# A change to a kernel

A Trainium2 kernel in raw Bass. Each change is traced through the code before it is run; then its result is given, and at the end why.

## The inputs

From the reference program:

~~~python
kernel_name = 'mk_decoder_preln_d2_seqx_r4_f83c89'
~~~

The reference program's inputs, by name, type and shape:

~~~text
x: float32 [16, 256, 256]
ctx_1024: float32 [16, 77, 256]
L0_attn_Wq_w: float32 [256, 256]
L0_attn_Wq_b: float32 [256]
L0_attn_Wk_w: float32 [256, 256]
L0_attn_Wk_b: float32 [256]
L0_attn_Wv_w: float32 [256, 256]
L0_attn_Wv_b: float32 [256]
L0_attn_convq_w: float32 [256, 256, 3]
L0_attn_convq_b: float32 [256]
L0_attn_convk_w: float32 [256, 256, 3]
L0_attn_convk_b: float32 [256]
L0_attn_qproj_w: float32 [256, 512]
L0_attn_qproj_b: float32 [256]
L0_attn_kproj_w: float32 [256, 512]
L0_attn_kproj_b: float32 [256]
L0_attn_tau1_w: float32 [512, 1, 3]
L0_attn_tau1_b: float32 [512]
L0_attn_tau2_w: float32 [16, 512, 1]
L0_attn_tau2_b: float32 [16]
L0_attn_del1_w: float32 [512, 1, 3]
L0_attn_del1_b: float32 [512]
L0_attn_del2_w: float32 [16, 512, 1]
L0_attn_del2_b: float32 [16]
L0_attn_out_w: float32 [256, 256]
L0_attn_out_b: float32 [256]
L0_xattn_Wq: float32 [256, 256]
L0_xattn_bq: float32 [256]
L0_xattn_Wk: float32 [256, 256]
L0_xattn_bk: float32 [256]
L0_xattn_Wv: float32 [256, 256]
L0_xattn_bv: float32 [256]
L0_xattn_Wp: float32 [256, 256]
L0_xattn_bp: float32 [256]
L0_ffn_W_router: float32 [8, 256]
L0_ffn_b_router: float32 [8]
L0_ffn_experts_inter: float32 [8, 256, 1024]
L0_ffn_experts_out: float32 [8, 1024, 256]
L1_attn_Wq: float32 [256, 256]
L1_attn_Wk: float32 [256, 256]
L1_attn_Wv: float32 [256, 256]
L1_attn_Wo: float32 [256, 256]
L1_xattn_w_cq: float32 [256]
L1_xattn_b_cq: float32 []
L1_xattn_w_c: float32 [256]
L1_xattn_b_c: float32 []
L1_xattn_w_q: float32 [256]
L1_xattn_b_q: float32 []
L1_xattn_W_l: float32 [256, 1024]
L1_xattn_b_l: float32 [256]
L1_ffn_gate_query: float32 [16, 256]
L1_ffn_log_temp: float32 []
L1_ffn_w1: float32 [16, 256, 1024]
L1_ffn_b1: float32 [16, 1024]
L1_ffn_w2: float32 [16, 1024, 256]
L1_ffn_b2: float32 [16, 256]
~~~

## The kernel

This version passes the check below. Parts that the changes do not touch are left out, as marked.

~~~python
from contextlib import ExitStack
import numpy as np
import concourse.bass as bass
from concourse import mybir
F32 = mybir.dt.float32
F16 = mybir.dt.float16
BF16 = mybir.dt.bfloat16
U32 = mybir.dt.uint32
ALU = mybir.AluOpType
ACT = mybir.ActivationFunctionType
AX = mybir.AxisListType
P = 128
B, S, D = 16, 256, 256
NT = S // P
TILES = B * NT
# ... lines 16 to 39 left out
class Order:
    def __init__(self, eng, sem):
        self.eng, self.sem, self.n = eng, sem, 0
    def step(self, ins):
        ins.then_inc(self.sem, 1)
        self.n += 1
        return self.n
    def wait(self, n=None):
        n = self.n if n is None else n
        if n:
            self.eng.wait_ge(self.sem, n)
    def restart(self):
        self.wait()
        self.eng.sem_clear(self.sem)
        self.n = 0
# ... lines 55 to 63 left out
        self.before, self.now = before, now
        self.after = None if now is None else now + 1
# ... lines 66 to 71 left out
def in_parities(eng, body, n=B // 2):
    body(0, Turn(0, 1), None, True)
    with eng.Fori(0, n // 2 - 1) as k:
        one, two, three = (eng.snap(k * 2 + m) for m in (1, 2, 3))
        body(1, Turn(one, two), Turn(eng.snap(k * 2), one), True)
        body(0, Turn(two, three), Turn(one, two), True)
    body(1, Turn(n - 1, n), Turn(n - 2, n - 1), False)
    return Turn(n - 1, n)
def stagger(eng, twins, front, half):
    def both(this, after, w_before):
# ... lines 82 to 86 left out
    both(first, second, None)
    with eng.Fori(1, B // 2 - 1) as i:
        this = Turn(i, eng.snap(i + 1))
        both(this, Turn(this.now, eng.snap(i + 2)), Turn(i - 1, i))
    both(last, None, Turn(last.before - 1, last.before))
    half(twins[1], last, None, None, last)
def stagger_ahead(eng, twins, front, half):
    def both(this, after, w_before):
# ... lines 95 to 99 left out
    both(first, second, None)
    with eng.Fori(1, B // 2 - 1) as i:
        this = Turn(i, eng.snap(i + 1))
        both(this, Turn(this.now, eng.snap(i + 2)), Turn(i - 1, i))
    both(last, None, Turn(last.before - 1, last.before))
# ... lines 105 to 108 left out
def split_product(pe, out, left, right, first, last):
    for n, (a, b) in enumerate(((0, 0), (0, 1), (1, 0))):
        mm = pe.matmul(out, left[a], right[b], start=first and n == 0, stop=last and n == 2)
    return mm
def keep_busy(pe, mem, bank, n):
    for _ in range(n):
        pe.matmul(bank.rearrange("p (r c) -> p r c", c=P), mem.ident16[:, :],
                  mem.ident16[:, :].unsqueeze(1).to_broadcast([P, 4, P]), start=True, stop=True)
def tiles(t, n=NT):
    return t.rearrange("p (n w) -> p n w", n=n)
def const_table():
    i = np.arange(P)
    c = {}
    c["ident"] = np.eye(P)
# ... lines 123 to 139 left out
    c["expert_base"] = np.tile(np.arange(E0) * CAP0, (P, TILES))
    c["expert_number"] = np.tile(np.arange(E0), (P, TILES))
    c["count"] = np.tile(i, (P, 1))
# ... lines 143 to 167 left out
def attention_weights(nc, mem, dram):
    with ExitStack() as ctx:
        sig = Signals(nc, ctx)
        raw = ctx.enter_context(nc.sbuf_tensor("fold_raw", [P, WA_COLS], F32))
        mid = ctx.enter_context(nc.sbuf_tensor("fold_mid", [P, 2 * KT * TAPS * D], F32))
        lb = ctx.enter_context(nc.sbuf_tensor("fold_lb", [P, 2 * KT * 3 * P], F32))
        cb = ctx.enter_context(nc.sbuf_tensor("fold_cb", [P, 2 * KT * P], F32))
# ... lines 175 to 180 stand in the diff
            return raw[:, a:z]
        mid_v = mid[:, :].rearrange("p (s h k o) -> p s h k o", s=2, h=KT, k=TAPS)
        lb_v = lb[:, :].rearrange("p (s h v t) -> p s h v t", s=2, h=KT, v=3)
        cb_v = cb[:, :].rearrange("p (s h t) -> p s h t", s=2, h=KT)
        taps = mem.const("taps").rearrange("p (v t) -> p v t", v=3)
# ... lines 186 to 188 left out
        with nc.Block() as block:
            @block.scalar
            def _(act):
                m = 0
                for s, (side, fold, bias) in enumerate(sides):
                    for k in range(TAPS):
                        for jh in range(KT):
                            act.wait_ge(sig["fold_made"], m + 1)
                            act.activation(part(fold[0], jh, k), banks[m % 4][:, 0:D], ACT.Copy
                                           ).then_inc(sig["fold_high"], 1)
# ... lines 199 to 204 stand in the diff
                sp.dma_start(mem.consts[:, :], dram["consts"]).then_inc(sig["small_loaded"], 16)
                sp.dma_start(mem.cols[:, :], dram["cols"]).then_inc(sig["small_loaded"], 16)
                sp.dma_start(mem.bias[:, :], dram["bias"].broadcast_to([P, BIAS_COLS])).then_inc(sig["small_loaded"], 16)
                sp.dma_start(raw[:, WA_COLS // 2:], dram["wa"][:, WA_COLS // 2:]).then_inc(sig["k_loaded"], 16)
# ... lines 209 to 213 left out
            def _(pe):
                n = 0
                for s, (side, fold, bias) in enumerate(sides):
# ... lines 217 to 231 left out
                for s, (side, fold, bias) in enumerate(sides):
# ... lines 233 to 244 left out
                for s, (side, fold, bias) in enumerate(sides):
# ... lines 246 to 252 left out
                                          start=k == 0 and ih == 0, stop=False)
                        for mh in range(KT):
                            mm = pe.matmul(out, cb_v[:, s, mh, :], tail[:, mh, :], start=False, stop=mh == KT - 1)
                        mm.then_inc(sig["bias_made"], 1)
# ... lines 257 to 264 stand in the diff
                    head = tiles(w(side + "_head"), KT)
                    for k in range(TAPS):
                        for ih in range(KT):
                            dve.wait_ge(sig["mid_made"], n + 1)
# ... lines 269 to 285 left out
                for s, (side, fold, bias) in enumerate(sides):
                    for k in range(TAPS):
                        for jh in range(KT):
                            high, low = (part(f, jh, k) for f in fold)
                            dve.wait_ge(sig["fold_high"], m + 1)
# ... lines 291 to 319 stand in the diff
                        dve.tensor_tensor(tiles(bias[:, :])[:, t, :], banks[4 + 2 * s + t][:, 0:D],
                                          mem.row("a_" + side), ALU.add)
            @block.gpsimd
            def _(pool):
                pool.wait_ge(sig["small_loaded"], 48)
                pool.tensor_copy(mem.ident16[:, :], mem.const("ident"))
# ... lines 326 to 341 left out
def variance(dve, order, stats, mean, var, tmp):
    st = stats[:, :].rearrange("p (t s) -> p t s", s=6)
    a, b, c = tmp[:3]
    dve.tensor_tensor(a, st[:, :, 1], st[:, :, 4], ALU.add)
    dve.tensor_tensor(b, st[:, :, 1], st[:, :, 4], ALU.subtract)
    order.step(dve.tensor_tensor(c, st[:, :, 2], st[:, :, 5], ALU.add))
    order.wait()
    order.step(dve.tensor_scalar(mean, a, 0.5, None, ALU.mult))
    order.wait()
    order.step(dve.tensor_tensor(a, b, b, ALU.mult))
    order.wait()
# ... lines 353 to 377 stand in the diff
        ins = dve.tensor_scalar(tiles(out)[:, t, :], mem.x[:, bass.ds(b * W2 + t * D, D)],
                                mem.mean[:, col], mem.rstd[:, col], ALU.subtract, ALU.mult)
    return ins
def transpose_entry(pe, mem, out, src):
    for h in range(KT):
        for t in range(NT):
            ins = pe.transpose(out[:, (h * NT + t) * P:(h * NT + t + 1) * P],
                               tiles(src)[:, t, h * P:(h + 1) * P], mem.const("ident"))
    return ins
def residual_add(dve, mem, b, now, ready, update, updated):
# ... lines 388 to 391 left out
    for t in range(NT):
        dve.bn_stats(mem.stats[:, bass.ds((b * NT + t) * 6, 6)], mem.x[:, bass.ds(b * W2 + t * D, D)])
# ... lines 394 to 397 left out
        ins = pe.transpose(o[:, c * P:(c + 1) * P], v[:, t, c, :], mem.ident16[:, :])
    return ins
def first_attention(nc, mem):
    with ExitStack() as ctx:
        sig = Signals(nc, ctx)
        folds = [[t[:, :].rearrange("p (h k o) -> p h k o", h=KT, k=TAPS) for t in parts]
                 for parts in (mem.fold_q, mem.fold_k)]
# ... lines 405 to 416 left out
        for p in range(2):
            def sb(name, cols, dt=F32):
                return ctx.enter_context(nc.sbuf_tensor(f"a_{name}{p}", [P, cols], dt))
# ... lines 420 to 449 left out
        with nc.Block() as block:
            @block.tensor
            def _(pe):
                def bias(out, n):
                    return pe.matmul(out, mem.ones[:, :], mem.bias_parts[:, n * D:(n + 1) * D], start=False, stop=True)
# ... lines 455 to 459 left out
                def project_v(u, i):
                    pe.wait_ge(u["x_parts_ready"], i.now)
                    pe.wait_ge(u["x_updated"], i.before)
                    for t in range(NT):
# ... lines 464 to 467 left out
                        mm = bias(u.high[:, t * D:(t + 1) * D], 0)
# ... lines 469 to 494 left out
                def sum_tau_delta(u, i):
                    pe.wait_ge(u["td_parts_ready"], i.now)
                    for t in range(NT):
                        for s in range(2):
                            mm = pe.matmul(u.low[:, (t * 2 + s) * H:(t * 2 + s + 1) * H],
                                           u.td_parts[:, s * S + t * P:s * S + (t + 1) * P], mem.const("quarters"),
# ... lines 501 to 510 left out
                def rows(u, i, s, before):
# ... lines 512 to 515 left out
                    elif s == 1 and before:
                        pe.wait_ge(other(u)["exp_done"], before.count(8, 8))
                    elif s >= 2:
# ... lines 519 to 530 left out
                def columns_of_scores(u, i, w, j, w_before, c):
# ... lines 532 to 537 left out
                    elif c == 1:
# ... lines 539 to 663 left out
            def _(act):
                def norm(u, i):
                    act.wait_ge(u["td_made"], i.before)
                    for t in range(NT):
                        col = bass.ds((i.before * 2 + u.p) * NT + t, 1)
                        ins = act.activation(tiles(u.xn[:, :])[:, t, :],
                                             mem.x[:, bass.ds((i.before * 2 + u.p) * W2 + t * D, D)], ACT.Identity,
                                             bias=mem.shift[:, col], scale=mem.rstd[:, col])
# ... lines 672 to 693 left out
                def exp_td(u, i):
                    act.wait_ge(u["td_logits"], i.now)
                    act.activation(u.td[:, :], u.td[:, :], ACT.Exp, scale=-1.0).then_inc(u["td_exp"], 1)
# ... lines 697 to 953 left out
def divide_by_sums(dve, u, now, order, o_bank, rec, on, floor=None):
# ... lines 955 to 965 left out
        ins = dve.tensor_tensor(tiles(on[:, :])[:, t, :].rearrange("p (h d) -> p h d", d=DH), o[:, :, 0:DH],
                                r.unsqueeze(2).to_broadcast([P, H, DH]), ALU.mult)
    ins.then_inc(u["on_ready"], 1)
def cross_attention(nc, mem, dram):
    with ExitStack() as ctx:
        sig = Signals(nc, ctx)
# ... lines 972 to 980 left out
        bias_parts, ones = (ctx.enter_context(nc.sbuf_tensor("b_" + n, [P, w], BF16))
                            for n, w in (("bias_parts", 4 * D), ("ones", P)))
        thirds = [ctx.enter_context(nc.sbuf_tensor(f"b_third{k}", [P, 4 * D], BF16)) for k in range(3)]
        left = ctx.enter_context(nc.sbuf_tensor("b_left", [P, 4 * D], F32))
        twins = []
        for p in range(2):
            def sb(name, cols, dt=F32):
                return ctx.enter_context(nc.sbuf_tensor(f"b_{name}{p}", [P, cols], dt))
# ... lines 989 to 1001 left out
        with nc.Block() as block:
# ... lines 1003 to 1010 left out
            def _(pe):
                def bias(out, name, rows=P):
# ... lines 1013 to 1018 left out
                def project_kv(u, i):
# ... lines 1020 to 1024 left out
                    bias(out, "x_kv", CTX).then_inc(u["kv_projected"], 1)
# ... lines 1026 to 1103 left out
            def _(act):
                act.preload_act_table(ACT.Exp)
                def norm(u, i):
                    act.wait_ge(u["xn_transposed"], i.before)
                    for t in range(NT):
                        col = bass.ds(i.before * 2 * NT + (u.p * NT + t), 1)
                        ins = act.activation(tiles(u.xn[:, :])[:, t, :],
                                             mem.x[:, bass.ds(i.before * 2 * W2 + (u.p * W2 + t * D), D)], ACT.Identity,
                                             bias=mem.shift[:, col], scale=mem.rstd[:, col])
# ... lines 1113 to 1200 left out
            def _(dve):
                order = Order(dve, sig["dve_step"])
                def split_bias(a, z):
                    here = mem.const("ident")
                    one, two, three = (t[:, a:z] for t in thirds)
                    rows, rest, parts = bias_rows[:, a:z], left[:, a:z], bias_parts[:, a:z]
                    order.step(dve.tensor_copy(one, rows))
                    order.wait()
                    order.step(dve.tensor_tensor(rest, rows, one, ALU.subtract))
                    order.wait()
                    order.step(dve.tensor_copy(two, rest))
                    order.wait()
                    dve.tensor_tensor(three, rest, two, ALU.subtract)
                    order.step(dve.tensor_scalar(parts, one, here[:, 0:1], None, ALU.mult))
                    for k, third in ((1, two), (2, three)):
                        order.wait()
                        ins = dve.scalar_tensor_tensor(out=parts, in0=third, scalar=here[:, k:k + 1], in1=parts,
                                                       op0=ALU.mult, op1=ALU.add)
                        if k == 1:
                            order.step(ins)
                    ins.then_inc(sig["bias_split"], 1)
# ... lines 1222 to 1261 left out
                def divide(u, i):
# ... lines 1263 to 1267 left out
                    for t in range(NT):
                        ins = dve.tensor_tensor(
                            u.o[:, t * D:(t + 1) * D].rearrange("p (h a d) -> p h a d", h=KT, d=DH),
                            u.weigh_bank[t][:, :, 0:P].rearrange("p h (a d) -> p h a d", d=DH),
                            u.rec_v[:, t, :, 0:8].unsqueeze(3).to_broadcast([P, KT, 8, DH]), ALU.mult)
# ... lines 1273 to 1281 left out
                def statistics(u, i):
                    dve.wait_ge(u["x_added"], i.now)
                    for t in range(NT):
                        at = value(dve, i.before * 2 + u.p) * NT + t
                        dve.bn_stats(mem.stats[:, bass.ds(at * 6, 6)], mem.x[:, bass.ds(at * D, D)])
                def front(w, j, v):
                    split_bias(0, 3 * D)
                    for u in twins:
                        dve.memset(u.v_v[:, :, P:NX], 1.0)
                        dve.tensor_copy(u.kv_v[:, :, NX:NW],
                                        mem.const("head_block")[:, P:NX].unsqueeze(1).to_broadcast([P, KT, 8]))
# ... lines 1293 to 1298 left out
                    split_bias(3 * D, 4 * D)
                    mask(w, j)
                    order.restart()
                def half(u, i, w, j, w_before, v):
# ... lines 1303 to 1318 left out
                    statistics(u, i)
# ... lines 1320 to 1322 left out
def routed_experts(nc, mem, dram):
    with ExitStack() as ctx:
        token = ctx.enter_context(nc.sbuf_tensor("c_token", [P, E0 * CAP0 // P], U32))
        with ExitStack() as early:
            logits = early.enter_context(nc.sbuf_tensor("c_logits", [P, TILES * E0], F32))
# ... lines 1328 to 1332 left out
class EntryLogits:
    R = 4
    def __init__(self, nc, mem, dram, name, xn, ctx, weights, experts, stored):
        def sb(n, cols):
            return ctx.enter_context(nc.sbuf_tensor(f"{name}_{n}", [P, cols], F32))
        self.mem, self.dram, self.experts, self.stored = mem, dram, experts, stored
        self.sig = Signals(nc, ctx)
# ... lines 1340 to 1348 left out
    def tensor(self, pe):
        sig, bank = self.sig, self.mem.banks
# ... lines 1351 to 1367 left out
        def turn_back(g):
# ... lines 1369 to 1371 left out
            for t in range(NT):
                mm = pe.transpose(bank[6 + g % 2][:, t * P:(t + 1) * P], self.by_expert[g % 2][:, t * P:(t + 1) * P],
                                  self.mem.const("ident"))
# ... lines 1375 to 1384 left out
        sig = self.sig
# ... lines 1386 to 1392 left out
        sig, mem, bank = self.sig, self.mem, self.mem.banks
# ... lines 1394 to 1418 left out
def router_logits(nc, mem, dram, xn, logits, stored):
    with ExitStack() as ctx:
        work = EntryLogits(nc, mem, dram, "c", xn, ctx, tiles(mem.w("router"), KT), E0, stored)
        by_entry = logits[:, :].rearrange("q (b t e) -> q b t e", t=NT, e=E0)
        with nc.Block() as block:
# ... lines 1424 to 1433 left out
            def _(dve):
                def finish(g, turned):
                    for t in range(NT):
                        ins = dve.tensor_tensor(by_entry[:, g * work.R:(g + 1) * work.R, t, :], turned[:, :, t, :],
                                                mem.row("router").unsqueeze(1).to_broadcast([P, work.R, E0]), ALU.add)
                    return ins
                work.vector(dve, finish)
def choose_experts(nc, mem, logits, token, stored):
    with ExitStack() as ctx:
        sig = Signals(nc, ctx)
        NE = TILES * E0
        def sb(name, cols):
            return ctx.enter_context(nc.sbuf_tensor("c_" + name, [P, cols], F32))
        w, cand, rest = sb("w", NE), sb("cand", NE), sb("rest", NE)
        sel = [sb(f"sel{k}", NE) for k in range(2)]
# ... lines 1449 to 1455 stand in the diff
        ST = E0 * CAP0 // P
# ... lines 1457 to 1462 stand in the diff
        def wide(t):
            return t[:, :].unsqueeze(2).to_broadcast([P, TILES, E0])
        number, base = mem.const("expert_number"), mem.const("expert_base")
        ap_v = [t[:, :].rearrange("p (t c) -> p t c", c=P) for t in at_place]
        it_v = [t[:, :].rearrange("p (t s c) -> p t s c", s=2, c=ST) for t in in_tile]
        with nc.Block() as block:
            @block.sync
            def _(sp):
                sp.wait_ge(stored, 16 * B)
            @block.scalar
# ... lines 1473 to 1478 stand in the diff
                pe.matmul(bank[0][:, 0:NE], mem.const("before"), chosen[:, :], start=True, stop=True)
                pe.matmul(bank[1][:, 0:NE], mem.const("taps")[:, 0:P], chosen[:, :], start=True,
# ... lines 1481 to 1486 stand in the diff
                mm.then_inc(sig["found"], 1)
            @block.vector
            def _(dve):
                order = Order(dve, sig["dve_step"])
# ... lines 1491 to 1497 stand in the diff
                do(dve.tensor_reduce(red[:, :], v(w), AX.X, ALU.add))
                do(dve.reciprocal(red[:, :], red[:, :]))
                do(dve.tensor_tensor(v(w), v(w), wide(red), ALU.mult))
                src = w
                for k in range(2):
                    do(dve.tensor_reduce(val[k][:, :], v(src), AX.X, ALU.max))
                    do(dve.tensor_tensor(v(cand), v(src), wide(val[k]), ALU.is_equal))
                    do(dve.scalar_tensor_tensor(out=cand[:, :], in0=cand[:, :], scalar=-64.0, in1=number, op0=ALU.mult,
                                                op1=ALU.add))
                    do(dve.tensor_reduce(red[:, :], v(cand), AX.X, ALU.min))
                    do(dve.tensor_tensor(v(sel[k]), v(cand), wide(red), ALU.is_equal))
                    if k == 0:
                        do(dve.scalar_tensor_tensor(out=rest[:, :], in0=sel[0][:, :], scalar=-2.0, in1=w[:, :],
                                                    op0=ALU.mult, op1=ALU.add))
                        src = rest
                do(dve.tensor_tensor(chosen[:, :], sel[0][:, :], sel[1][:, :], ALU.add))
                do(dve.scalar_tensor_tensor(out=chosen[:, :], in0=w[:, :], scalar=0.0, in1=chosen[:, :], op0=ALU.is_gt,
# ... lines 1515 to 1517 left out
                do(dve.tensor_copy(total[:, :], bank[1][:, 0:NE]))
                for e in range(E0):
                    ins = dve.tensor_tensor_scan(v(upto)[:, :, e], mem.const("taps")[:, 0:TILES], v(total)[:, :, e], 0.0,
                                                 ALU.mult, ALU.add)
                do(ins)
                do(dve.tensor_tensor(upto[:, :], upto[:, :], total[:, :], ALU.subtract))
                do(dve.tensor_tensor(pos[:, :], bank[0][:, 0:NE], upto[:, :], ALU.add))
                do(dve.scalar_tensor_tensor(out=keep[:, :], in0=pos[:, :], scalar=float(CAP0), in1=chosen[:, :],
                                            op0=ALU.is_lt, op1=ALU.mult))
                do(dve.tensor_tensor(pos[:, :], pos[:, :], base, ALU.add))
                for k in range(2):
                    do(dve.tensor_tensor(prod[:, :], sel[k][:, :], keep[:, :], ALU.mult))
                    do(dve.tensor_reduce(kept[:, :], v(prod), AX.X, ALU.add))
                    do(dve.tensor_tensor(prod[:, :], prod[:, :], pos[:, :], ALU.mult))
                    do(dve.tensor_reduce(slot[:, :], v(prod), AX.X, ALU.add))
# ... lines 1533 to 1546 stand in the diff
                    do(dve.tensor_scalar(it_v[k][:, :, 1, :], it_v[k][:, :, 0, :], mem.const("partition"), None, ALU.mult))
                    dve.tensor_tensor(it_v[k][:, :, 0, :], it_v[k][:, :, 0, :],
                                      count16[:, 0:TILES].unsqueeze(2).to_broadcast([P, TILES, ST]), ALU.mult
                                      ).then_inc(sig["one_hot"], 1)
                    dve.wait_ge(sig["one_hot"], k + 1)
                dve.wait_ge(sig["found"], 1)
                do(dve.tensor_copy(found[:, :], bank[2][:, 0:2 * ST]))
                do(dve.scalar_tensor_tensor(out=found[:, 0:ST], in0=found[:, 0:ST], scalar=float(P),
# ... lines 1555 to 1562 left out
def expert_blocks(nc, mem, dram, token):
# ... lines 1564 to 1566 left out
    with ExitStack() as ctx:
        sig = Signals(nc, ctx)
        def sb(name, cols, dt=F32):
            return ctx.enter_context(nc.sbuf_tensor("c_" + name, [P, cols], dt))
# ... lines 1571 to 1579 left out
        w1_v, xt_v = ([tiles(t[:, :], KT) for t in parts] for parts in (w1, xt))
        hid_v = [tiles(t[:, :], IT) for t in hid]
        w2_v = [[tiles(t[:, :], IT) for t in parts] for parts in w2]
        with nc.Block() as block:
# ... lines 1584 to 1607 left out
            def _(pe):
                def turn_slots(e, first):
                    pe.wait_ge(sig["gathered"], e.count(16 * CT, 16 * CT))
                    for k, (bk, h, at, n) in enumerate(TURNED):
                        if not first:
                            pe.wait_ge(sig["h_hi"], e.count(NH, k - 3) if k < 3 else e.before * NH)
                        for c in range(n):
                            ct = at + c
                            mm = pe.transpose(bank[bk][:, c * P:(c + 1) * P],
                                              xg[:, ct * D + h * P:ct * D + (h + 1) * P], mem.const("ident"))
# ... lines 1618 to 1647 left out
            def _(act):
                act.preload_act_table(ACT.Relu)
# ... lines 1650 to 1660 left out
                def expert(p, e, more):
                    act.wait_ge(sig["y_made"], e.count(CT, 0))
                    for n in range(NH):
# ... lines 1664 to 1667 left out
                        act.activation(h32[n % 4][:, :], src, ACT.Relu)
                        act.activation(hid_v[0][:, it, c * HALF:(c + 1) * HALF], src, ACT.Relu).then_inc(sig["h_hi"], 1)
# ... lines 1670 to 1736 left out
def linear_attention(nc, mem, dram):
    with ExitStack() as ctx:
        sig = Signals(nc, ctx)
# ... lines 1740 to 1751 left out
        one, eps = (ctx.enter_context(nc.sbuf_tensor("d_" + n, [P, 1], F32)) for n in ("one", "eps"))
        twins = []
        for p in range(2):
            def sb(name, cols, dt=F32):
                return ctx.enter_context(nc.sbuf_tensor(f"d_{name}{p}", [P, cols], dt))
# ... lines 1757 to 1764 left out
            u.stats, u.moments = sb("stats", NT * 6), sb("moments", NT * 2)
# ... lines 1766 to 1785 left out
        with nc.Block() as block:
            @block.tensor
            def _(pe):
# ... lines 1789 to 1843 left out
                def multiply_first(u, i):
# ... lines 1845 to 1848 left out
                    for c in range(4):
                        one, two = (product(u, 0, p, c) for p in range(2))
                    one.then_inc(u["multiplied0"], 1)
# ... lines 1852 to 1951 left out
            def _(act):
                act.preload_act_table_set("natural_log_exp_and_others")
                act.activation(w_half[0], w_in, ACT.Copy).then_inc(sig["w_high_made"], 1)
                def inverse_deviation(u, i):
                    act.wait_ge(u["var_ready"], i.now)
                    act.activation(u.log_var[:, :], u.var, ACT.Ln, bias=eps[:, :]).then_inc(u["log_ready"], 1)
                    act.wait_ge(u["log_ready"], i.now)
                    act.activation(u.rstd[:, :], u.log_var[:, :], ACT.Exp, scale=-0.5).then_inc(u["rstd_ready"], 1)
                def norm(u, i):
                    act.wait_ge(u["norm_ready"], i.now)
                    for t in range(NT):
                        ins = act.activation(tiles(u.xn[:, :])[:, t, :],
                                             mem.x[:, bass.ds((i.before * 2 + u.p) * W2 + t * D, D)], ACT.Identity,
                                             bias=u.shift[:, t:t + 1], scale=u.rstd[:, t:t + 1])
# ... lines 1966 to 1995 left out
                def mask(u, i, s):
# ... lines 1997 to 1999 left out
                    act.activation(prods[s][:, 4 * P:8 * P], u.ring_bank[1], ACT.Relu).then_inc(u["masked1"], 1)
# ... lines 2001 to 2107 left out
            def _(dve):
                order = Order(dve, sig["dve_step"])
                dve.tensor_copy(ident_b[:, :], mem.const("ident"))
# ... lines 2111 to 2130 left out
                def scales(u, i):
# ... lines 2132 to 2140 left out
                    ins.then_inc(u["var_ready"], 1)
                def shift(u, i):
# ... lines 2143 to 2171 left out
                def take_first_keys(u, i):
                    dve.wait_ge(u["kv_made"], i.now)
                    dve.tensor_tensor(u.kv_v, tiles(u.high, KT), mem.const("head_block32").unsqueeze(1)
                                      .to_broadcast([P, KT, 2 * P]), ALU.mult).then_inc(u["kv_ready"], 1)
# ... lines 2176 to 2257 left out
def coattention(nc, mem, dram):
    with ExitStack() as ctx:
        sig = Signals(nc, ctx)
# ... lines 2261 to 2269 left out
        for p in range(2):
            def sb(name, cols, dt=F32):
                return ctx.enter_context(nc.sbuf_tensor(f"e_{name}{p}", [P, cols], dt))
# ... lines 2273 to 2293 left out
        with nc.Block() as block:
# ... lines 2295 to 2396 left out
            def _(act):
                act.preload_act_table(ACT.Exp)
                def norm(q, i, done):
                    for u in twins:
                        act.wait_ge(u["q2c_made"], done)
                        for t in range(NT):
                            col = bass.ds(i.before * 2 * NT + (u.p * NT + t), 1)
                            ins = act.activation(tiles(u.xn[q][:, :])[:, t, :],
                                                 mem.x[:, bass.ds(i.before * 2 * W2 + (u.p * W2 + t * D), D)], ACT.Identity,
                                                 bias=mem.shift[:, col], scale=mem.rstd[:, col])
# ... lines 2407 to 2461 left out
            def _(dve):
# ... lines 2463 to 2486 left out
                def pair(q, i, ago, more):
# ... lines 2488 to 2507 left out
                    for u in twins:
# ... lines 2509 to 2511 left out
                        dve.reciprocal(u.e_sum[0:1, :], u.e_sum[0:1, :]).then_inc(u["e_sum_ready"], 1)
# ... lines 2513 to 2542 left out
GROUPS, EB = 2, B // 2
def sinkhorn_experts(nc, mem, dram, out):
    with ExitStack() as ctx:
        def sb(name, cols, dt=F32, c=ctx):
            return c.enter_context(nc.sbuf_tensor("f_" + name, [P, cols], dt))
# ... lines 2548 to 2558 left out
def gate_logits(nc, mem, dram, xn, out, logits, stored):
    with ExitStack() as ctx:
        sig = Signals(nc, ctx)
# ... lines 2562 to 2564 left out
        with nc.Block() as block:
            @block.sync
            def _(sp):
                work.sync(sp)
                sp.dma_start(out.rearrange("(t p) d -> p t d", p=P), tiles(mem.x[:, :], TILES)).then_inc(stored, 16)
# ... lines 2570 to 2577 left out
            def _(dve):
                def finish(g, turned):
                    if g == 0:
                        dve.wait_ge(sig["temp_ready"], 1)
                        dve.reciprocal(inv_temp[:, :], inv_temp[:, :]).then_inc(sig["inv_temp_ready"], 1)
# ... lines 2583 to 2586 left out
def sinkhorn(nc, mem, logits, affinity):
    STEPS, N = 6, EB * NT
    with ExitStack() as ctx:
        sig = Signals(nc, ctx)
        def sb(name, cols):
            return [ctx.enter_context(nc.sbuf_tensor(f"f_{name}{g}", [P, cols], F32)) for g in range(GROUPS)]
# ... lines 2593 to 2675 left out
def choose_tokens(nc, mem, affinity, rows, gates, stored):
    with ExitStack() as ctx:
        sig = Signals(nc, ctx)
        def sb(name, cols, dt=F32):
            return ctx.enter_context(nc.sbuf_tensor("f_" + name, [P, cols], dt))
        best, where = sb("best", GROUPS * CAP1), sb("where", GROUPS * CAP1, U32)
        token, left = sb("token", GROUPS * CAP1), sb("left", GROUPS * S)
        bank = mem.banks
        with nc.Block() as block:
# ... lines 2685 to 2688 left out
            def _(pe):
                pe.wait_ge(sig["best_ready"], 1)
                pe.transpose(bank[1][:, 0:P], best[:, :], mem.const("ident")).then_inc(sig["gates_made"], 1)
                pe.wait_ge(sig["token_ready"], 1)
                pe.transpose(bank[2][:, 0:P], token[:, :], mem.const("ident")).then_inc(sig["rows_made"], 1)
# ... lines 2694 to 2723 left out
def gated_experts(nc, mem, dram, out, rows, gates):
# ... lines 2725 to 2727 left out
    with ExitStack() as ctx:
        sig = Signals(nc, ctx)
        def sb(name, cols, dt=F32):
            return ctx.enter_context(nc.sbuf_tensor("f_" + name, [P, cols], dt))
# ... lines 2732 to 2745 left out
        with nc.Block() as block:
# ... lines 2747 to 2802 left out
            def _(act):
# ... lines 2804 to 2816 left out
                def expert(p, e, more):
                    act.wait_ge(sig["y_made"], e.count(CT, 0))
                    act.wait_ge(sig["w1_loaded"], e.count(32, 32))
                    for n in range(NH):
                        it, c = divmod(n, 2)
                        src, bias = bank[2 * c + it % 2], b1[p][:, it:it + 1]
                        act.wait_ge(sig["h_made"], e.count(NH, n + 1))
                        act.wait_ge(sig["h_lo"], e.count(NH, max(n - 3, 0)))
                        act.activation(h32[n % 4][:, :], src, ACT.Gelu_apprx_tanh, bias=bias).then_inc(sig["h_full"], 1)
                        act.activation(hid_v[0][:, it, c * HALF:(c + 1) * HALF], src, ACT.Gelu_apprx_tanh, bias=bias
# ... lines 2827 to 2924 left out
class Memory:
    def __init__(self, nc, ctx):
        def sb(name, cols, dt=F32):
            return ctx.enter_context(nc.sbuf_tensor(name, [P, cols], dt))
        self.x = sb("x", TILES * D)
        self.stats = sb("stats", TILES * 6)
        self.mean, self.rstd, self.shift = (sb(n, TILES) for n in ("mean", "rstd", "shift"))
        self.consts = sb("consts", CONST_COLS)
        self.cols = sb("cols", COL_COLS)
        self.bias = sb("bias", BIAS_COLS)
        self.wb = sb("wb", WB_COLS)
        self.ident16 = sb("ident16", P, F16)
        self.sig = Signals(nc, ctx)
# ... lines 2938 to 2940 left out
    def attention(self, nc, ctx):
        def sb(name, cols, dt=F32):
            return ctx.enter_context(nc.sbuf_tensor(name, [P, cols], dt))
# ... lines 2944 to 2947 left out
        self.bias_parts, self.ones = sb("bias_parts", 2 * D, BF16), sb("ones", P, BF16)
        self.x_pad = [sb(f"x_pad{p}", KT * (S + 2)) for p in range(2)]
    def stacks(self, nc, ctx):
        def sb(name, cols, dt=F32):
            return ctx.enter_context(nc.sbuf_tensor(name, [P, cols], dt))
        self.slot = [sb(f"slot{k}", TILES, U32) for k in range(2)]
        self.choice_weight = [sb(f"choice_weight{k}", TILES) for k in range(2)]
# ... lines 2955 to 2957 left out
    def const(self, name):
        a, z = CONST_AT[name]
        return self.consts[:, a:z]
    def row(self, name):
        a, z = BIAS_AT[name]
        return self.bias[:, a:z]
# ... lines 2964 to 2966 left out
def decoder(nc, dram, out):
    with ExitStack() as ctx:
        mem = Memory(nc, ctx)
        dram["slots_out"] = nc.dram_tensor("slots_out", (E0 * CAP0, D), F32).ap()
        dram["tokens"] = nc.dram_tensor("tokens", (B * S, D), F32).ap()
        with ExitStack() as stacks:
            mem.stacks(nc, stacks)
            with ExitStack() as attn:
# ... lines 2975 to 2981 stand in the diff
            cross_attention(nc, mem, dram)
            clear_signals(nc)
            norm_scales(nc, mem, "c")
# ... lines 2985 to 2988 left out
        norm_scales(nc, mem, "e")
        coattention(nc, mem, dram)
        clear_signals(nc)
        norm_scales(nc, mem, "f")
# ... lines 2993 to 2996 left out
def packed(order, parts):
    out = np.concatenate([parts[n] for n in order], 1)
    return np.ascontiguousarray(out, np.float32)
def lay_out(i):
# ... lines 3001 to 3038 left out
    return {
        "x": i["x"].reshape(TILES, P, D).transpose(1, 0, 2).reshape(P, TILES * D),
        "wa": packed(WA_AT, wa), "wb": packed(WB_AT, wb), "consts": packed(CONST_AT, CONSTS),
        "cols": packed(COL_AT, cols),
        "bias": packed(BIAS_AT, {k: v.reshape(1, -1) for k, v in rows.items()}),
# ... lines 3044 to 3063 left out
~~~

## The check

Each version is built for the chip and then run in the instruction-level simulator with its race detector on. The run must end, and the outputs must be finite and agree with the reference within bounds. A version can fail by a data race, a semaphore race, a deadlock, NaN or inf, wrong values, a read of memory that it has not written, or a refusal by the build. The simulator fills memory that was never written with NaN and refuses most reads of bytes that still belong to an earlier tile.

## Change 1, to the kernel above

~~~diff
--- before.py
+++ after.py
@@ -175,6 +175,7 @@
         thirds = [ctx.enter_context(nc.sbuf_tensor(f"fold_third{k}", [P, 2 * D], BF16)) for k in range(3)]
         left = ctx.enter_context(nc.sbuf_tensor("fold_left", [P, 2 * D], F32))
         banks = mem.banks
+        tmp = [ctx.enter_context(nc.sbuf_tensor(f"fold_tmp{k}", [P, TILES], F32)) for k in range(4)]
         first = WB_AT["x_q"][0]
         def w(name):
             a, z = WA_AT[name]
@@ -199,6 +200,7 @@
                             m += 1
                 act.wait_ge(sig["wb_loaded"], 16)
                 act.activation(mem.w_v[0][:, :], mem.w("a_v"), ACT.Copy).then_inc(sig["w_v_high"], 1)
+                standard_deviation(act, sig, tmp)
             @block.sync
             def _(sp):
                 sp.dma_start(raw[:, 0:WA_COLS // 2], dram["wa"][:, 0:WA_COLS // 2]).then_inc(sig["q_loaded"], 16)
@@ -257,8 +259,25 @@
             @block.vector
             def _(dve):
                 FOLDS = 2 * TAPS * KT
+                order = Order(dve, sig["dve_step"])
+                both, parts, here = mem.bias[:, 0:2 * D], mem.bias_parts[:, :], mem.const("ident")
                 def statistics(t):
-                    dve.bn_stats(mem.stats[:, t * 6:(t + 1) * 6], mem.x[:, t * D:(t + 1) * D])
+                    return dve.bn_stats(mem.stats[:, t * 6:(t + 1) * 6], mem.x[:, t * D:(t + 1) * D])
+                def split_bias(n):
+                    if n == 0:
+                        ins = dve.tensor_copy(thirds[0][:, :], both)
+                    elif n == 1:
+                        ins = dve.tensor_tensor(left[:, :], both, thirds[0][:, :], ALU.subtract)
+                    elif n == 2:
+                        ins = dve.tensor_copy(thirds[1][:, :], left[:, :])
+                    elif n == 3:
+                        dve.tensor_tensor(thirds[2][:, :], left[:, :], thirds[1][:, :], ALU.subtract)
+                        ins = dve.tensor_scalar(parts, thirds[0][:, :], here[:, 0:1], None, ALU.mult)
+                    else:
+                        ins = dve.scalar_tensor_tensor(out=parts, in0=thirds[n - 3][:, :], scalar=here[:, n - 3:n - 2],
+                                                       in1=parts, op0=ALU.mult, op1=ALU.add)
+                    order.step(ins)
+                    order.wait()
                 n = 0
                 for s, (side, fold, bias) in enumerate(sides):
                     dve.wait_ge(sig[side + "_loaded"], 16)
@@ -291,29 +310,20 @@
                             dve.tensor_tensor(low, banks[m % 4][:, 0:D], high, ALU.subtract
                                               ).then_inc(sig["fold_copied"], 1)
                             m += 1
+                            if m <= 6:
+                                split_bias(m - 1)
                             if m == FOLDS // 2:
                                 dve.wait_ge(sig["x_loaded"], 16)
                             if m >= FOLDS // 2:
                                 for t in range(4):
                                     statistics(4 * (m - FOLDS // 2) + t)
                 for t in range(4 * (FOLDS // 2 + 1), TILES):
-                    statistics(t)
+                    ins = statistics(t)
+                order.step(ins)
                 dve.wait_ge(sig["w_v_high"], 1)
                 dve.tensor_tensor(mem.w_v[1][:, :], mem.w("a_v"), mem.w_v[0][:, :], ALU.subtract)
-                order = Order(dve, sig["dve_step"])
-                both, parts, here = mem.bias[:, 0:2 * D], mem.bias_parts[:, :], mem.const("ident")
-                order.step(dve.tensor_copy(thirds[0][:, :], both))
                 order.wait()
-                order.step(dve.tensor_tensor(left[:, :], both, thirds[0][:, :], ALU.subtract))
-                order.wait()
-                order.step(dve.tensor_copy(thirds[1][:, :], left[:, :]))
-                order.wait()
-                dve.tensor_tensor(thirds[2][:, :], left[:, :], thirds[1][:, :], ALU.subtract)
-                order.step(dve.tensor_scalar(parts, thirds[0][:, :], here[:, 0:1], None, ALU.mult))
-                for k in (1, 2):
-                    order.wait()
-                    order.step(dve.scalar_tensor_tensor(out=parts, in0=thirds[k][:, :], scalar=here[:, k:k + 1],
-                                                        in1=parts, op0=ALU.mult, op1=ALU.add))
+                mean_scales(dve, order, sig, mem, tmp)
                 for s, (side, fold, bias) in enumerate(sides):
                     for t in range(NT):
                         dve.wait_ge(sig["bias_made"], 2 * s + t + 1)
@@ -353,25 +363,28 @@
     order.step(dve.tensor_scalar(a, a, 0.25, LN_EPS, ALU.mult, ALU.add))
     order.wait()
     return dve.scalar_tensor_tensor(out=var, in0=c, scalar=1.0 / D, in1=a, op0=ALU.mult, op1=ALU.add)
+def mean_scales(dve, order, sig, mem, tmp):
+    a, b, c, std = (t[:, :] for t in tmp)
+    variance(dve, order, mem.stats, mem.mean[:, :], b, (a, b, c)).then_inc(sig["var_ready"], 1)
+    dve.wait_ge(sig["std_ready"], 1)
+    order.step(dve.reciprocal(mem.rstd[:, :], std))
+    order.wait()
+    dve.scalar_tensor_tensor(out=mem.shift[:, :], in0=mem.mean[:, :], scalar=-1.0, in1=mem.rstd[:, :],
+                             op0=ALU.mult, op1=ALU.mult)
+def standard_deviation(act, sig, tmp):
+    act.wait_ge(sig["var_ready"], 1)
+    act.activation(tmp[3][:, :], tmp[1][:, :], ACT.Sqrt).then_inc(sig["std_ready"], 1)
 def norm_scales(nc, mem, name):
     with ExitStack() as ctx:
         sig = Signals(nc, ctx)
-        tmp = ctx.enter_context(nc.sbuf_tensor(name + "_ln_tmp", [P, 4 * TILES], F32))
-        a, b, c, std = (tmp[:, i * TILES:(i + 1) * TILES] for i in range(4))
+        tmp = [ctx.enter_context(nc.sbuf_tensor(f"{name}_ln_tmp{k}", [P, TILES], F32)) for k in range(4)]
         with nc.Block() as block:
             @block.vector
             def _(dve):
-                order = Order(dve, sig["ln_step"])
-                variance(dve, order, mem.stats, mem.mean[:, :], b, (a, b, c)).then_inc(sig["var_ready"], 1)
-                dve.wait_ge(sig["std_ready"], 1)
-                order.step(dve.reciprocal(mem.rstd[:, :], std))
-                order.wait()
-                dve.scalar_tensor_tensor(out=mem.shift[:, :], in0=mem.mean[:, :], scalar=-1.0, in1=mem.rstd[:, :],
-                                         op0=ALU.mult, op1=ALU.mult)
+                mean_scales(dve, Order(dve, sig["ln_step"]), sig, mem, tmp)
             @block.scalar
             def _(act):
-                act.wait_ge(sig["var_ready"], 1)
-                act.activation(std, b, ACT.Sqrt).then_inc(sig["std_ready"], 1)
+                standard_deviation(act, sig, tmp)
 def normalize(dve, mem, b, out):
     for t in range(NT):
         col = bass.ds(b * NT + t, 1)
@@ -1449,7 +1462,7 @@
         chosen, total, upto, pos, keep, prod = (sb(n, NE) for n in ("chosen", "total", "upto", "pos", "keep", "prod"))
         red = sb("red", TILES)
         val = [sb(f"val{k}", TILES) for k in range(2)]
-        kept, slot, tile = (sb(n, TILES) for n in ("kept", "slot", "tile"))
+        kept, slot, tile, place = (sb(n, TILES) for n in ("kept", "slot", "tile", "place32"))
         place16, tile16 = (ctx.enter_context(nc.sbuf_tensor("c_" + n, [P, TILES], F16)) for n in ("place", "tile16"))
         count16 = ctx.enter_context(nc.sbuf_tensor("c_count", [P, P], F16))
         ints = ctx.enter_context(nc.sbuf_tensor("c_ints", [P, TILES], U32))
@@ -1457,6 +1470,7 @@
         at_place = [ctx.enter_context(nc.sbuf_tensor(f"c_at_place{k}", [P, TILES * P], F16)) for k in range(2)]
         in_tile = [ctx.enter_context(nc.sbuf_tensor(f"c_in_tile{k}", [P, TILES * 2 * ST], F16)) for k in range(2)]
         found = sb("found", 2 * ST)
+        neg_place, one = sb("neg_place", TILES), sb("one", 1)
         bank = mem.banks
         def v(t):
             return t[:, :].rearrange("p (t e) -> p t e", e=E0)
@@ -1473,6 +1487,14 @@
             def _(act):
                 act.wait_ge(sig["shifted"], 1)
                 act.activation(w[:, :], w[:, :], ACT.Exp).then_inc(sig["exp_done"], 1)
+                act.wait_ge(sig["count_ready"], 1)
+                act.wait_ge(sig["place_ready"], 1)
+                for t in range(TILES):
+                    ins = act.activation(ap_v[0][:, t, :], count16[:, :], ACT.Square, bias=neg_place[:, t:t + 1])
+                ins.then_inc(sig["squared"], 1)
+                act.wait_ge(sig["squared"], 1)
+                act.activation(at_place[0][:, :], at_place[0][:, :], ACT.Relu, bias=one[:, :], scale=-1.0
+                               ).then_inc(sig["first_places"], 1)
             @block.tensor
             def _(pe):
                 pe.wait_ge(sig["chosen_ready"], 1)
@@ -1481,6 +1503,8 @@
                           stop=True).then_inc(sig["counted"], 1)
                 for k in range(2):
                     pe.wait_ge(sig["one_hot"], k + 1)
+                    if k == 0:
+                        pe.wait_ge(sig["first_places"], 1)
                     for t in range(TILES):
                         mm = pe.matmul(bank[2][:, 0:2 * ST], ap_v[k][:, t, :], it_v[k][:, t, :, :],
                                        start=k == 0 and t == 0, stop=k == 1 and t == TILES - 1)
@@ -1491,7 +1515,8 @@
                 def do(ins):
                     order.step(ins)
                     order.wait()
-                dve.tensor_copy(count16[:, :], mem.const("count"))
+                dve.memset(one[:, :], 1.0)
+                dve.tensor_copy(count16[:, :], mem.const("count")).then_inc(sig["count_ready"], 1)
                 do(dve.tensor_reduce(red[:, :], v(logits), AX.X, ALU.max))
                 dve.tensor_tensor(v(w), v(logits), wide(red), ALU.subtract).then_inc(sig["shifted"], 1)
                 dve.wait_ge(sig["exp_done"], 1)
@@ -1533,14 +1558,20 @@
                     do(dve.tensor_tensor(mem.choice_weight[k][:, :], val[k][:, :], kept[:, :], ALU.mult))
                     do(dve.tensor_copy(mem.slot[k][:, :], slot[:, :]))
                     do(dve.tensor_scalar(ints[:, :], mem.slot[k][:, :], 127, None, ALU.bitwise_and))
-                    do(dve.tensor_copy(place16[:, :], ints[:, :]))
+                    if k == 0:
+                        do(dve.tensor_copy(place[:, :], ints[:, :]))
+                        dve.tensor_scalar(neg_place[:, :], place[:, :], -1.0, None, ALU.mult
+                                          ).then_inc(sig["place_ready"], 1)
+                    else:
+                        do(dve.tensor_copy(place16[:, :], ints[:, :]))
                     do(dve.tensor_scalar(ints[:, :], mem.slot[k][:, :], 7, None, ALU.logical_shift_right))
                     do(dve.tensor_copy(tile[:, :], ints[:, :]))
                     do(dve.scalar_tensor_tensor(out=tile[:, :], in0=tile[:, :], scalar=1.0, in1=kept[:, :], op0=ALU.add,
                                                 op1=ALU.mult))
                     do(dve.tensor_scalar(tile16[:, :], tile[:, :], -1.0, None, ALU.add))
-                    dve.tensor_tensor(ap_v[k], count16[:, :].unsqueeze(1).to_broadcast([P, TILES, P]),
-                                      place16[:, :].unsqueeze(2).to_broadcast([P, TILES, P]), ALU.is_equal)
+                    if k == 1:
+                        dve.tensor_tensor(ap_v[k], count16[:, :].unsqueeze(1).to_broadcast([P, TILES, P]),
+                                          place16[:, :].unsqueeze(2).to_broadcast([P, TILES, P]), ALU.is_equal)
                     do(dve.tensor_tensor(it_v[k][:, :, 0, :],
                                          count16[:, 0:ST].unsqueeze(1).to_broadcast([P, TILES, ST]),
                                          tile16[:, :].unsqueeze(2).to_broadcast([P, TILES, ST]), ALU.is_equal))
@@ -2975,7 +3006,6 @@
                 mem.attention(nc, attn)
                 attention_weights(nc, mem, dram)
                 clear_signals(nc)
-                norm_scales(nc, mem, "a")
                 first_attention(nc, mem)
             clear_signals(nc)
             norm_scales(nc, mem, "b")
~~~

### Trace

1. Hunks in order.
- attention_weights: `tmp`, four F32 tensors [P, TILES], TILES = 16*2 = 32, so 128 bytes each per partition.
- ACT: `standard_deviation(act, sig, tmp)` appended after the `w_v_high` activation.
- DVE: `order` moved to the top, `split_bias(n)` defined, `statistics` returns its instruction.
- DVE fold loop: `split_bias(m - 1)` for m = 1..6; the last statistics instruction is stepped; the old split is removed; `mean_scales` is called.
- `mean_scales` and `standard_deviation` factored out; `norm_scales` uses four tensors.
- choose_experts: `place`, `neg_place`, `one`; ACT builds `at_place[0]` by Square and Relu; PE waits `first_places`; DVE skips is_equal for k = 0.
- decoder: `norm_scales(nc, mem, "a")` removed.

2. Split order. The six calls n = 0..5 write thirds[0], left, thirds[1], thirds[2] with parts, then parts for thirds[1] and thirds[2]. For n = 4, `thirds[n - 3]` is thirds[1] with `here[:, 1:2]`; for n = 5, thirds[2] with `here[:, 2:3]`. The old code used k = 1, 2: the same. At n = 3, thirds[2] is written without its own step, but the `order.step` is on the next DVE instruction; DVE is strict FIFO, and the later step's wait follows that second instruction's completion. The removed code had the same pair. FOLDS = 2*TAPS*KT with KT = 2 and TAPS = 3 (x_pad S + 2) is 12, so m reaches 6.

3. Are `mem.bias` and `mem.const("ident")` loaded before m = 1? They come by the SP DMAs incrementing `small_loaded` to 48. DVE's own wait on it lies in left-out lines if anywhere. Transitively: m = 1 follows `dve.wait_ge(sig["fold_high"], m + 1)`, ACT waits `fold_made`, which PE produces using operands. `taps = mem.const("taps")`, from the same consts DMA, feeds `lb_v`/`cb_v`, presumably built on DVE before its own fold loop; the wait for consts must precede that. `mem.consts` is incremented by 16 of a semaphore shared by three DMAs, so a sound wait on it is for 48, as the Pool line `pool.wait_ge(sig["small_loaded"], 48)` does. The exact DVE line is left out; the printed lines show no break.

4. Does the in-loop `order.wait()` deadlock? It waits on DVE's own finished instruction; no other engine is involved. At m = 1, step count n = 1, wait 1. Closed by `step` and `wait` using the same counter. `dve_step` is created in this function's Signals; the old code also named it, so no new clash appears.

5. Statistics. m >= 6 emits t = 4*(m-6)..+3. m = 6 gives 0..3, m = 12 gives 24..27, and `range(4 * (FOLDS // 2 + 1), TILES)` = range(28, 32) gives 28..31. All 32 tiles are covered. `ins` is therefore bound; order.n becomes 7. Then the w_v subtract is issued, then `order.wait()` waits for 7. Completion of the last bn_stats on the DVE queue covers earlier ones, in-order on that engine. `variance` then reads stats safely.

6. `variance` and `mean_scales` with tmp. `a, b, c, std` are tmp[0..3]; variance gets var = b and tmp = (a, b, c). Inside: a sum, b difference; c; wait; mean; wait; a = b*b; wait; lines partly left out, then a scaled, wait, and var = c/D + a written to b. Old code passed the same aliasing. `then_inc(var_ready)`; ACT waits 1, reads tmp[1] = b, writes tmp[3] = std, increments std_ready; DVE waits 1 and reciprocates std. Buffers match.

7. Deadlock between ACT and DVE? ACT reaches `standard_deviation` after `w_v_high`. DVE waits `w_v_high` 1 before mean_scales. ACT then waits var_ready, DVE provides it with no further ACT need. After that DVE waits `bias_made`, from PE. PE's bias products depend on thirds-independent fold inputs and are not held by ACT's last instruction. No cycle appears. The name `var_ready` could clash only within attention_weights' own Signals; the printed parts do not use it.

8. Who reads `bias_parts`, `rstd`, `shift` next? first_attention reads `mem.bias_parts`, `mem.shift`, `mem.rstd` after the Block ends and `clear_signals(nc)`. The removed norm_scales had its own Signals and its own Block; first_attention's sig is fresh after the clear that precedes it. Before, norm_scales "a" came between the clear and first_attention with no clear after it, so removal leaves fewer pending names. The last `shift` write carries no increment, as in the removed block, and the Block end separates it from the next Block.

9. Later additions to bias: `dve.tensor_tensor(tiles(bias[:, :])[:, t, :], ..., mem.row("a_" + side), ...)` reads mem.bias, which the split only reads. `both = mem.bias[:, 0:2 * D]` was the same slice before. Does anything write `mem.bias` earlier? No printed line does.

10. Space: tmp adds 512 bytes beside the fold buffers. The total cannot be formed from the print. In choose_experts, place and neg_place add 256 bytes and one 4 bytes; small growth.

11. choose_experts, ACT. `ap_v[0][:, t, :]` = (count + neg_place[t])^2. `bias=neg_place[:, t:t + 1]` is [P,1] F32, legal. count is 0..127, exact in F16; place is slot & 127, 0..127. Square reaches 127^2 = 16129, under the F16 limit of 65504; rounding keeps nonzero values >= 1, and zero exact. Relu(1 - sq) is 1 at zero, 0 elsewhere: the one-hot. Square's budget is 1 ULP, so a square of 1 may be off by an ULP in fp32, which rounds to 1 in F16. The result agrees with is_equal.

12. Ordering there. `count_ready` guards count16 and also the earlier `memset` of `one` by FIFO. `place_ready` is on neg_place's write. neg_place reads `place`, written by a `do`, so waited. ACT waits `squared` 1 on the last of 32 before the in-place Relu; strict FIFO covers the rest. Race on `one`: memset precedes the count copy on DVE with completion signalled by the later copy; in-order completion covers it, and place_ready comes much later still.

13. DVE reuse. After neg_place at k = 0 without a wait, the next do writes ints from slot, not place. At k = 1, `place` is not rewritten; place16 is, and it is no longer read by k = 0. `count16` is only read. neg_place is written once. No WAR remains. `place32` versus "place" names differ: place16 is named "c_place", the new one "c_place32", both distinct.

14. PE: k = 0 waits `one_hot` 1 and `first_places` 1. At k = 1 `one_hot` 2, incremented by the in_tile multiply after the DVE is_equal on ap_v[1], earlier in FIFO with waited steps between. ACT never waits on anything that PE raises after its wait on `first_places`, or on later DVE, so no cycle. DVE's wait on `found` is met by PE after ACT finishes.

15. `w` is used by ACT's Exp only before; the `squared` name is new. mem.slot bitwise lines are unchanged. ident/`here` scalars are F32 [P,1], with in0 BF16, as before. The Copy/Sqrt/Square/Relu functions need table loads, which the back end places before each activation that needs one per the Trainium skill's ScalarE page; `ACT.Sqrt` occurs in the old norm_scales and Relu, Square are ordinary functions.

16. Weighing. No fault was found in printed lines. The riskiest new access is `split_bias(0)` reading mem.bias at m = 1; it rests on a small_loaded wait of DVE that lies in left-out lines, made plausible by the consts use and closed only that far. The next riskiest is ACT's in-place Relu, closed by `act.wait_ge(sig["squared"], 1)`. The forecast is a pass.

Verdict before the run: it passes the check (chance of passing: 83 in 100).

### Result

The version passed the check.

## Why change 1 passed

A near version failed with a data race:

~~~text
RaceCondition: Single-core race (core 0)
READ(stats) without proper synchronization with prior op WRITE(stats) which is DVE instruction #44, but this READ is only synchronized with DVE instructions through #43.
Prior Instruction I-268 : DVE BNStats out=[dt.float32@stats_set+48:[[192, 128], [1, 6]]] in=[dt.float32@x_set+2048:[[8192, 128], [1, 256]]] 
Current Instruction I-302 : DVE TensorTensor out=[dt.float32@fold_tmp0_set:[[32, 128], [1, 32]]] in=[dt.float32@stats_set+1:[[192, 128], [6, 32]], dt.float32@stats_set+4:[[192, 128], [6, 32]]] op=AluOpType.add 
~~~

From that version to this one:

~~~diff
--- before.py
+++ after.py
@@ -263,5 +263,5 @@
                 both, parts, here = mem.bias[:, 0:2 * D], mem.bias_parts[:, :], mem.const("ident")
                 def statistics(t):
-                    dve.bn_stats(mem.stats[:, t * 6:(t + 1) * 6], mem.x[:, t * D:(t + 1) * D])
+                    return dve.bn_stats(mem.stats[:, t * 6:(t + 1) * 6], mem.x[:, t * D:(t + 1) * D])
                 def split_bias(n):
                     if n == 0:
@@ -319,7 +319,9 @@
                                     statistics(4 * (m - FOLDS // 2) + t)
                 for t in range(4 * (FOLDS // 2 + 1), TILES):
-                    statistics(t)
+                    ins = statistics(t)
+                order.step(ins)
                 dve.wait_ge(sig["w_v_high"], 1)
                 dve.tensor_tensor(mem.w_v[1][:, :], mem.w("a_v"), mem.w_v[0][:, :], ALU.subtract)
+                order.wait()
                 mean_scales(dve, order, sig, mem, tmp)
                 for s, (side, fold, bias) in enumerate(sides):
~~~

The easiest place to break is the read of `mem.stats` by `variance` inside `mean_scales`. It now runs in the same Block and on the same engine as the 32 `bn_stats` that write those bytes. The rule comes from the Trainium skill's VectorE page: queue order and the DRAIN do not make a same-engine read-after-write safe, and a semaphore wait does. The checker's message applies the same rule.

`order.step(ins)` after the last tile, with `order.wait()` before `mean_scales`, supplies that wait. Six split steps plus this one make the count 7.

The near version has neither line. Its message names the pair: a `BNStats` writing `stats_set+48`, which is tile 8 (8*6 = 48, and 8*256 = 2048 in `x`), and the first add of `variance`, which reads columns 1 and 4 of all 32 tiles. That read was ordered only through DVE #43, one instruction before the write. The ordering up to #43 likely came back through the fold semaphores; those PE lines are left out.

The starting kernel had the same unstepped `statistics(t)`. There `variance` ran in `norm_scales`, a separate Block after `attention_weights` and `clear_signals(nc)`, and the removed call took that boundary away. The pass settles nothing about a chip.

The trace in hindsight. The forecast was right. Step 5 decided it: it counts 32 tiles, reaches `order.n` 7 and ties the wait to the last `bn_stats`, the very lines the near version lacks.

Step 9 is false where it asks "Does anything write `mem.bias` earlier? No printed line does." The SP block prints `sp.dma_start(mem.bias[:, :], dram["bias"].broadcast_to([P, BIAS_COLS]))`, which step 3 had counted among the three DMAs. Step 6 is wrong in one remark, that lines of `variance` are "partly left out": the print leaves out lines 326 to 341 and next lines 388 to 391, so the whole function is shown.

Step 16 ranks `split_bias(0)` and the Relu as riskiest, above the stats read. Step 3's wait on `small_loaded` rested on left-out lines and a guess, and FOLDS = 12 in step 2 was inferred. The pass settles, for the simulator, the bias-read doubt of step 3.

To carry over. When a consumer moves from a later Block into the Block of its same-engine DVE producers, check that the last producer or a later compute instruction of that engine increments a semaphore and that the consumer's engine waits for it, or that an explicit drain stands between, since the Block boundary no longer orders them.
